# Splitting the transposed load of the quantised hidden tile into two halves, with the matching semaphore counts in the down projection

A Trainium2 kernel in raw Bass, reviewed for correctness before it was run.

## The reference

~~~python
import numpy as np
import jax
import jax.numpy as jnp
def _softmax(x, axis=-1):
    return jax.nn.softmax(x, axis=axis)
def _gelu(x):
    return jax.nn.gelu(x, approximate=True)
def _silu(x):
    return jax.nn.silu(x)
def _sigmoid(x):
    return jax.nn.sigmoid(x)
def _layernorm(x, axis=-1, eps=1e-05):
    m = jnp.mean(x, axis=axis, keepdims=True)
    v = jnp.var(x, axis=axis, keepdims=True)
    return (x - m) / jnp.sqrt(v + eps)
def _scatter_add(tgt, idx, src, axis=0):
    return tgt.at[idx].add(src)
def _segment_sum(src, seg, n):
    return jax.ops.segment_sum(src, seg, n)
kernel_name = 'mk_seq_postln_d1_jaxref_r4_80e6c5'
def setup_inputs(seed: int=0):
    np.random.seed(seed)
    _w = jnp.asarray
    def _L0_attn_setup():
        import jax, jax.numpy as jnp
        import numpy as np
        N_EMBD = 256
        N_HEAD = 16
        HEAD_SIZE = N_EMBD // N_HEAD
        B, T = (8, 1024)
        EPS = 0.001
        key = jax.random.key(seed)
        k1, k2, k3 = jax.random.split(key, 3)
        x = jax.random.normal(k1, (B, T, N_EMBD), dtype=jnp.float32)
        Wqkv = jax.random.normal(k2, (3 * N_EMBD, N_EMBD), dtype=jnp.float32) * 0.02
        bqkv = jnp.zeros((3 * N_EMBD,), dtype=jnp.float32)
        Wproj = jax.random.normal(k3, (N_EMBD, N_EMBD), dtype=jnp.float32) * 0.02
        bproj = jnp.zeros((N_EMBD,), dtype=jnp.float32)
        scale = jnp.asarray(1.0 / np.sqrt(HEAD_SIZE), dtype=jnp.float32)
        return {'x': x, 'Wqkv': Wqkv, 'bqkv': bqkv, 'Wproj': Wproj, 'bproj': bproj, 'scale': scale}
    _L0_attn_in = _L0_attn_setup()
    def _L0_ffn_setup():
        import jax, jax.numpy as jnp
        import numpy as np
        B, S, N_EMBD = (4, 1024, 256)
        HIDDEN = 4 * N_EMBD
        M_BITS_FC = 3
        M_BITS_PROJ = 3
        BLOCK_K = 32
        def block_quant(v, m_bits, bk):
            *lead, K = v.shape
            vb = v.reshape(*lead, K // bk, bk)
            amax = jnp.max(jnp.abs(vb), axis=-1, keepdims=True)
            tiny = jnp.asarray(2.0 ** (-126), v.dtype)
            e = jnp.floor(jnp.log2(jnp.maximum(amax, tiny)))
            scale = jnp.exp2(e - m_bits)
            q = jnp.round(vb / scale) * scale
            q = vb + jax.lax.stop_gradient(q - vb)
            return q.reshape(v.shape)
        def lowprec_linear(x, w, b, m_bits, bk):
            xq = block_quant(x, m_bits, bk)
            wq = block_quant(w, m_bits, bk)
            return jnp.einsum('bsk,nk->bsn', xq, wq) + b
        key = jax.random.key(seed)
        k0, k1, k2 = jax.random.split(key, 3)
        x = jax.random.normal(k0, (B, S, N_EMBD), jnp.float32)
        w_fc = jax.random.normal(k1, (HIDDEN, N_EMBD), jnp.float32) * (1.0 / np.sqrt(N_EMBD))
        b_fc = jnp.zeros((HIDDEN,), jnp.float32)
        w_proj = jax.random.normal(k2, (N_EMBD, HIDDEN), jnp.float32) * (1.0 / np.sqrt(HIDDEN))
        b_proj = jnp.zeros((N_EMBD,), jnp.float32)
        return {'x': x, 'w_fc': w_fc, 'b_fc': b_fc, 'w_proj': w_proj, 'b_proj': b_proj}
    _L0_ffn_in = _L0_ffn_setup()
    _d = {'L0_attn_x': _L0_attn_in['x'], 'L0_attn_Wqkv': _L0_attn_in['Wqkv'], 'L0_attn_bqkv': _L0_attn_in['bqkv'], 'L0_attn_Wproj': _L0_attn_in['Wproj'], 'L0_attn_bproj': _L0_attn_in['bproj'], 'L0_attn_scale': _L0_attn_in['scale'], 'L0_ffn_w_fc': _L0_ffn_in['w_fc'], 'L0_ffn_b_fc': _L0_ffn_in['b_fc'], 'L0_ffn_w_proj': _L0_ffn_in['w_proj'], 'L0_ffn_b_proj': _L0_ffn_in['b_proj']}
    _x0 = _d['L0_attn_x']
    _d['L0_attn_x'] = jax.random.normal(jax.random.fold_in(jax.random.key(seed), 1), (2, 2048, 256), dtype=_x0.dtype)
    del _x0
    return _d
def reference(L0_attn_x, L0_attn_Wqkv, L0_attn_bqkv, L0_attn_Wproj, L0_attn_bproj, L0_attn_scale, L0_ffn_w_fc, L0_ffn_b_fc, L0_ffn_w_proj, L0_ffn_b_proj):
    def _L0_attn_ref(x, Wqkv, bqkv, Wproj, bproj, scale):
        import jax, jax.numpy as jnp
        import numpy as np
        N_EMBD = 256
        N_HEAD = 16
        HEAD_SIZE = N_EMBD // N_HEAD
        B, T = (8, 1024)
        EPS = 0.001
        Bsz, Tlen, C = x.shape
        H, D = (N_HEAD, HEAD_SIZE)
        qkv = jnp.einsum('btc,ec->bte', x, Wqkv) + bqkv
        q, k, v = jnp.split(qkv, 3, axis=-1)
        q = q.reshape(Bsz, Tlen, H, D) * scale
        k = k.reshape(Bsz, Tlen, H, D) * scale
        v = v.reshape(Bsz, Tlen, H, D)
        q = jax.nn.elu(q) + 1.0
        k = jax.nn.elu(k) + 1.0
        kv = k * v
        k_cumsum = jnp.cumsum(k, axis=1)
        kv_cumsum = jnp.cumsum(kv, axis=1)
        denom = jnp.einsum('bthd,bthd->bth', q, k_cumsum)
        denom = jnp.clip(denom, EPS, None)[..., None]
        y = q * kv_cumsum / denom
        y = y.reshape(Bsz, Tlen, C)
        return jnp.einsum('btc,ec->bte', y, Wproj) + bproj
    def _L0_ffn_ref(x, w_fc, b_fc, w_proj, b_proj):
        import jax, jax.numpy as jnp
        import numpy as np
        B, S, N_EMBD = (4, 1024, 256)
        HIDDEN = 4 * N_EMBD
        M_BITS_FC = 3
        M_BITS_PROJ = 3
        BLOCK_K = 32
        def block_quant(v, m_bits, bk):
            *lead, K = v.shape
            vb = v.reshape(*lead, K // bk, bk)
            amax = jnp.max(jnp.abs(vb), axis=-1, keepdims=True)
            tiny = jnp.asarray(2.0 ** (-126), v.dtype)
            e = jnp.floor(jnp.log2(jnp.maximum(amax, tiny)))
            scale = jnp.exp2(e - m_bits)
            q = jnp.round(vb / scale) * scale
            q = vb + jax.lax.stop_gradient(q - vb)
            return q.reshape(v.shape)
        def lowprec_linear(x, w, b, m_bits, bk):
            xq = block_quant(x, m_bits, bk)
            wq = block_quant(w, m_bits, bk)
            return jnp.einsum('bsk,nk->bsn', xq, wq) + b
        h = lowprec_linear(x, w_fc, b_fc, M_BITS_FC, BLOCK_K)
        h = jax.nn.gelu(h, approximate=False)
        return lowprec_linear(h, w_proj, b_proj, M_BITS_PROJ, BLOCK_K)
    x = L0_attn_x
    x = _layernorm(x + _L0_attn_ref(x, L0_attn_Wqkv, L0_attn_bqkv, L0_attn_Wproj, L0_attn_bproj, L0_attn_scale), axis=-1)
    x = _layernorm(x + _L0_ffn_ref(x, L0_ffn_w_fc, L0_ffn_b_fc, L0_ffn_w_proj, L0_ffn_b_proj), axis=-1)
    return x
_drawn_inputs = setup_inputs
def setup_inputs(seed=0):
    import zlib
    import numpy as np
    out = dict(_drawn_inputs(seed))
    spreads = {'L0_attn_bqkv': (0.0, 0.1),
     'L0_attn_bproj': (0.0, 0.1),
     'L0_ffn_b_fc': (0.0, 0.1),
     'L0_ffn_b_proj': (0.0, 0.1)}
    factors = {'L0_attn_Wqkv': 4.485}
    for name, (base, spread) in spreads.items():
        noise = np.random.default_rng([zlib.crc32(name.encode()), seed]).standard_normal(out[name].shape)
        drawn = base * np.exp(spread * noise) if base else spread * noise
        out[name] = jnp.asarray(drawn.astype(out[name].dtype))
    for name, factor in factors.items():
        out[name] = (out[name] * factor).astype(out[name].dtype)
    return out
~~~

## The kernel before

This version passed the check below.

Parts that the change does not touch are left out, as marked.

~~~python
from contextlib import ExitStack
import concourse.bass as bass
from concourse import mybir
F32 = mybir.dt.float32
BF16 = mybir.dt.bfloat16
F16 = mybir.dt.float16
U32 = mybir.dt.uint32
U16 = mybir.dt.uint16
ALU = mybir.AluOpType
ACT = mybir.ActivationFunctionType
AX_X = mybir.AxisListType.X
P = 128
HEADS = 16
LN_EPS = 1e-5
DEN_EPS = 1e-3
BLOCK_K = 32
MANTISSA = 3
EXPONENT_BITS = 0x7F80
EXPONENT_WORD = EXPONENT_BITS << 16
F16_STEP = 2.0 ** -24
PRODUCT_STEP = (2.0 ** -MANTISSA / F16_STEP) ** 2
BIAS = 127
TO_GRID = (2 * BIAS + MANTISSA - 24) << 7
# ... lines 24 to 27 left out
def block_kernel(nc, x, Wqkv, bqkv, Wproj, bproj, scale, w_fc, b_fc, w_pr, b_pr, out):
    BATCH, T, C = x.shape
    HID = w_fc.shape[0]
    CC = C // P
    TILES = 4
    TOK = TILES * P
    ROUNDS = T // TOK
    CHUNKS = BATCH * ROUNDS
    E = 3 * C // P
    HC = HID // P
    HALF = HID // 2
    HD = C // HEADS
    HPC = P // HD
    XB = C // BLOCK_K
    HB = HID // BLOCK_K
    NB = (HID + 2 * C) // P
    WARM_UP = 20
    HT = 3
    ALL = slice(0, TILES)
    PAIR = (slice(0, 2), slice(2, 4))
    assert BATCH == 2 and CC == 2 and E == 6 and HALF == 512 and TOK == 512
    x_d = x.rearrange("b (r t p) c -> b r p t c", t=TILES, p=P)
    out_d = out.rearrange("b (r t p) c -> b r p t c", t=TILES, p=P)
    with ExitStack() as ctx:
        def sb(name, shape, dt=F32):
            return ctx.enter_context(nc.sbuf_tensor(name, shape, dt))
        def bank(name):
            return ctx.enter_context(nc.psum_tensor(name, [P, 512], F32))
        def sem(name):
            return ctx.enter_context(nc.semaphore(name))
# ... lines 58 to 67 left out
        w_fcT = sb("w_fcT", [P, CC, HID], BF16)
        w_prT = sb("w_prT", [P, HC, C], BF16)
        w_inv = sb("w_inv", [P, 2, HC * XB], BF16)
        w_pow = sb("w_pow", [P, 2, HC * XB, 2], BF16)
        bqkv_sb = sb("bqkv_sb", [P, E])
        zbias = sb("zbias", [P, 4])
# ... lines 74 to 106 left out
        h_round = sb("h_round", [P, 2, HID], F16)
        hq = sb("hq", [P, TILES, HID], BF16)
        hT = sb("hT", [P, HT, HC, P], BF16)
        r2 = sb("r2", [P, TILES, C])
        w_fc_sb = h[:, 0:2].rearrange("p t n -> p (t n)").rearrange("p (e c) -> p e c", c=C)
        w_pr_sb = h[:, 2:4]
        w_round = h_round[:, :, :].rearrange("p t n -> p (t n)")
        w_q = [hq[:, 2 * n:2 * n + 2].rearrange("p t n -> p (t n)") for n in range(2)]
        negmean2 = sb("negmean2", [P, TILES])
        vareps2 = sb("vareps2", [P, TILES])
# ... lines 117 to 126 left out
        x_amax = vbank[:, 136:136 + TILES * XB]
        w_amax = vbank[:, 168:168 + 2 * HC * XB].rearrange("p (n g) -> p n g", n=2)
        stats1, stats2 = (vbank[:, 296 + 24 * n:320 + 24 * n].rearrange("p (t s) -> p t s", t=TILES) for n in range(2))
        mv1, mv2 = (vbank[:, 344 + 8 * n:352 + 8 * n].rearrange("p (t s) -> p t s", s=2) for n in range(2))
# ... lines 131 to 147 left out
        s_bsplit, s_brow = sem("biases_split"), sem("bias_rows_ready")
        s_masks = sem("masks_ready")
        s_one = sem("one_ready")
        s_xT_ps = sem("xT_in_psum")
        s_xT = sem("xT_ready")
        s_qkv = [sem(f"{a}_in_psum") for a in "qkv"]
        s_z = [sem(f"{a}_activated") for a in "qk"]
        s_relu = [sem(f"{a}_relu_ready") for a in "qk"]
        s_f = [sem(f"{a}_feature_ready") for a in "qk"]
        s_kv = sem("kv_ready")
        s_ksum = sem("k_summed")
        s_kvsum = sem("kv_summed")
        s_qk = sem("qk_ready")
        s_num = sem("num_ready")
        s_den_ps = sem("den_in_psum")
        s_den = sem("den_clipped")
        s_rec = sem("rec_ready")
        s_recw = sem("rec_wide_ready")
        s_recb = sem("rec_broadcast")
        s_y = sem("y_ready")
        s_proj = sem("proj_in_psum")
        s_r1 = sem("residual1_ready")
        s_st1 = sem("stats1_ready")
        s_mv1 = sem("mean_var1_ready")
        s_ve1 = sem("vareps1_ready")
        s_rs1 = sem("rstd1_ready")
        s_sh1 = sem("shift1_ready")
        s_x1 = sem("x1_ready")
        s_xamax, s_xexp, s_xinv, s_xpow = sem("x_amax_done"), sem("x_exponent_done"), sem("x_grid_ready"), sem("x_power_ready")
        s_xround = sem("x_rounded")
        s_xq = sem("xq_ready")
        s_xqT = sem("xqT_ready")
        s_h_ps = sem("h_in_psum")
        s_h = sem("h_ready")
        s_hamax, s_hexp, s_hinv, s_hpow = sem("h_amax_done"), sem("h_exponent_done"), sem("h_grid_ready"), sem("h_power_ready")
        s_hround = sem("h_rounded")
        s_hq = sem("hq_ready")
        s_hT_ps, s_xqT_ps = sem("last_hT_in_psum"), sem("xqT_in_psum")
        s_table = sem("act_table_loaded")
        s_hT = [sem(f"hT_ready{slot}") for slot in range(HT)]
        s_down = sem("down_in_psum")
        s_r2 = sem("residual2_ready")
        s_st2 = sem("stats2_ready")
        s_mv2 = sem("mean_var2_ready")
        s_ve2 = sem("vareps2_ready")
        s_rs2 = sem("rstd2_ready")
        s_sh2 = sem("shift2_ready")
        s_o = sem("out_ready")
        s_o_last = sem("last_out_ready")
        block = ctx.enter_context(nc.Block())
        STEPS = 4
        @block.sync
        def _(sp):
            Wqkv_d = Wqkv.rearrange("(e p) c -> p e c", p=P)
            sp.dma_start(x_sb[:, 0], x_d[0, 0]).then_inc(s_x[0], 16)
            sp.dma_start(Wqkv_sb[:, 2:4], Wqkv_d[:, 2:4]).then_inc(s_wk, 16)
            sp.dma_start(Wqkv_sb[:, 0:2], Wqkv_d[:, 0:2]).then_inc(s_wq_in, 16)
            sp.dma_start(Wqkv_sb[:, 4:6], Wqkv_d[:, 4:6]).then_inc(s_wv, 16)
            sp.dma_start(w_fc_sb, w_fc.rearrange("(e p) c -> p e c", p=P)).then_inc(s_wfc, 16)
            sp.dma_start(w_pr_sb, w_pr.rearrange("(e p) c -> p e c", p=P)).then_inc(s_wpr, 16)
            sp.dma_start(x_sb[:, 1], x_d[1, 0]).then_inc(s_x[1], 16)
            def load_bias_rows():
                sp.wait_ge(s_bsplit, 5)
                sp.wait_ge(s_rows0, 1)
                for r in range(3):
                    sp.dma_start(bias_rows[r:r + 1, 0:HID], b_part[:, r, 0:HC]).then_inc(s_brow, 16)
                    sp.dma_start(bias_rows[r:r + 1, HID:HID + C], b_part[:, r, HC:HC + CC]).then_inc(s_brow, 16)
                    sp.dma_start(bias_rows[r:r + 1, HID + C:], b_part[:, r, HC + CC:]).then_inc(s_brow, 16)
            def load(n):
                wait(sp, s_r1, 2 * n - 2)
                sp.dma_start(x_sb[:, n % 2], x_d[n % 2, n // 2]).then_inc(s_x[n % 2], 16)
            def turn_xq(n):
                wait(sp, s_xq, n + 1)
                wait(sp, s_h_ps, 8 * n)
                sp.dma_start_transpose(xqT[:, :, :, :].rearrange("p t c n -> p (t c) n"),
                                       xq[:, :, :].rearrange("p t c -> p (t c)")).then_inc(s_xqT, 16)
            def turn_hq(n, t):
                wait(sp, s_hq, 4 * n + t + 1)
                wait(sp, s_down, 4 * n + t + 1 - HT)
                slot = (4 * n + t) % HT
                sp.dma_start_transpose(hT[:, slot], hq[:, t]).then_inc(s_hT[slot], 16)
            def store(n):
                wait(sp, s_o, n + 1)
                sp.dma_start(out_d[n % 2, n // 2], o_sb[:, :, :]).then_inc(s_out, 16)
            def store_half(n, g):
                for t in (2 * g, 2 * g + 1):
                    sp.wait_ge(s_o_last, t + 1)
                    sp.dma_start(out_d[n % 2, n // 2, :, t], o_sb[:, t]).then_inc(s_out, 16)
                if g == 1:
                    sp.wait_ge(s_out, 16 * (CHUNKS - 1 + TILES))
            load_bias_rows()
            load(2)
            turn_hq(0, 0)
            turn_hq(0, 1)
            turn_hq(0, 3)
            turn_hq(0, 2)
            load(3)
            turn_xq(1)
            turn_hq(1, 0)
            def step(s):
                n = s + 1
                turn_hq(n, 1)
                turn_hq(n, 2)
                n = s
                store(n)
                n = s + 4
                load(n)
                n = s + 1
                turn_hq(n, 3)
                n = s + 2
                turn_xq(n)
                turn_hq(n, 0)
            for s in range(STEPS):
                step(s)
            turn_hq(5, 1)
            turn_hq(5, 2)
            store(4)
            turn_hq(5, 3)
            turn_xq(6)
            turn_hq(6, 0)
            turn_hq(6, 1)
            turn_hq(6, 2)
            store(5)
            turn_hq(6, 3)
            store(6)
            store_half(7, 0)
            store_half(7, 1)
        @block.gpsimd
        def _(pool):
            nc.gpsimd.memset(ident[:, :], 0.0).then_inc(s_id, 1)
            pool.wait_ge(s_id, 1)
            nc.gpsimd.affine_select(out=ident[:, :], in_=ident[:, :], compare_op=ALU.not_equal, fill=1.0, base=0,
                                    pattern=[[-1, P]], channel_multiplier=1).then_inc(s_id, 1)
            nc.gpsimd.memset(minus_half[:, :], -0.5).then_inc(s_half, 1)
            pool.wait_ge(s_half, 1)
            def q_times_ksum(n, b, c):
                wait(pool, s_f[0], 2 * n + c + 1)
                wait(pool, s_ksum, 2 * n + c + 1)
                nc.gpsimd.tensor_tensor(qk[:, c], qf[:, c], ksum[:, b, c], ALU.mult).then_inc(s_qk, 1)
            def q_times_kvsum(n, b, c):
                wait(pool, s_kvsum, 2 * n + c + 1)
                nc.gpsimd.tensor_tensor(num[:, c], qf[:, c], kvsum[:, b, c], ALU.mult).then_inc(s_num, 1)
            def scale_shift(done, ts, vareps, rstd, negmean, shift, s_ve, s_rs, s_sh):
                wait(pool, s_ve, done)
                nc.gpsimd.tensor_tensor(rstd[:, ts], vareps[:, ts], minus_half[:, ts], ALU.pow).then_inc(s_rs, 1)
                wait(pool, s_rs, done)
                nc.gpsimd.tensor_tensor(shift[:, ts], negmean[:, ts], rstd[:, ts], ALU.mult).then_inc(s_sh, 1)
            def round_tiles(done, b, ts):
                groups = (ts.stop - ts.start) * XB
                wait(pool, s_xinv, done)
                nc.gpsimd.tensor_tensor(x_round[:, ts.start * C:ts.stop * C].rearrange("p (g j) -> p g j", j=BLOCK_K),
                                        x1[:, b, ts].rearrange("p t (g j) -> p (t g) j", j=BLOCK_K),
                                        x_inv[:, ts.start * XB:ts.stop * XB].unsqueeze(2).broadcast_to([P, groups, BLOCK_K]),
                                        ALU.mult).then_inc(s_xround, 1)
            def round_x(n, b):
                round_tiles(n + 1, b, ALL)
            def round_x_half(n, b, g):
                round_tiles(n + g + 1, b, PAIR[g])
            def round_h(S, t):
                wait(pool, s_hinv, 4 * S + t + 1)
                if t >= 2:
# ... lines 309 to 313 left out
            def round_w(n):
# ... lines 315 to 318 left out
                nc.gpsimd.tensor_tensor(w_round.rearrange("p (g j) -> p g j", j=BLOCK_K), w,
                                        w_inv[:, n].unsqueeze(2).broadcast_to([P, HC * XB, BLOCK_K]),
                                        ALU.mult).then_inc(s_w_round, 1)
            def scale_shift_1(n):
# ... lines 323 to 383 left out
            round_h(6, 1)
            round_h(6, 2)
            round_h(6, 3)
            scale_shift_1_half(7, 0)
            scale_shift_1_half(7, 1)
            round_x_half(7, 1, 0)
            round_x_half(7, 1, 1)
            scale_shift_2(6)
            round_h(7, 0)
            round_h(7, 1)
            round_h(7, 2)
            round_h(7, 3)
            scale_shift_2_half(7, 0)
            scale_shift_2_half(7, 1)
        @block.scalar
        def _(act):
            act.dma_start(scale_sb[:, :], scale.rearrange("(o c) -> o c", o=1).broadcast_to([P, 1])).then_inc(s_scale, 16)
            with nc.allow_non_contiguous_dma(reason="768 biases, once"):
                act.dma_start(bqkv_sb[:, :], bqkv.rearrange("(e p) -> p e", p=P)).then_inc(s_bqkv, 16)
            act.dma_start(b_cols[:, HC:HC + CC], bproj.rearrange("(p j) -> p j", p=P)).then_inc(s_bias, 16)
            act.dma_start(b_cols[:, HC + CC:], b_pr.rearrange("(p j) -> p j", p=P)).then_inc(s_bias, 16)
            act.dma_start(b_cols[:, 0:HC], b_fc.rearrange("(p j) -> p j", p=P)).then_inc(s_bias, 16)
            act.dma_start(Wproj_sb[:, :, :], Wproj.rearrange("(e p) c -> p e c", p=P)).then_inc(s_wproj, 16)
            def load_table():
                act.wait_ge(s_half, 1)
                nc.scalar.activation(table[:, :], minus_half[:, :], ACT.Exp).then_inc(s_table, 1)
            def copy_wqkT(part, ps):
                lo = (C, 0)[part]
                act.wait_ge(s_scale, 16)
                act.wait_ge(s_wT_ps, part + 1)
                nc.scalar.activation(WqkvT[:, :, lo:lo + C], ps[:, :].rearrange("p (c n) -> p c n", c=CC), ACT.Copy,
                                     scale=scale_sb[:, 0:1]).then_inc(s_wT, 1)
            def copy_wvT():
                act.wait_ge(s_wT_ps, 3)
                nc.scalar.copy(WqkvT[:, :, 2 * C:3 * C], bbank[0][:, :].rearrange("p (c n) -> p c n", c=CC)).then_inc(s_wT, 1)
            def copy_xT(n, c, ps):
                wait(act, s_xT_ps, 2 * n + c + 1)
                nc.scalar.copy(xT[:, c], ps[:, :]).then_inc(s_xT, 1)
            def activate(n, a, c, ps):
                row = CC * a + c
                if isinstance(n, int) and n == 0:
                    act.wait_ge(s_zb, 3)
                wait(act, s_qkv[a], 2 * n + c + 1)
                wait(act, s_f[a], 2 * n + c - 1)
                nc.scalar.activation(expz[:, a, c], ps[:, :], ACT.Relu, bias=zbias_neg[:, row:row + 1], scale=-1.0).then_inc(s_relu[a], 1)
                wait(act, s_relu[a], 2 * n + c + 1)
                nc.scalar.activation(expz[:, a, c], expz[:, a, c], ACT.Exp, scale=-1.0).then_inc(s_z[a], 1)
            def gelu(n, t, half):
                wait(act, s_h_ps, 8 * n + 2 * t + half + 1)
                nc.scalar.activation(h[:, t, half * HALF:(half + 1) * HALF], hbank[half][:, :], ACT.Gelu).then_inc(s_h, 1)
            def widen_rec(S):
                wait(act, s_rec, S + 1)
                nc.scalar.copy(rec_wide[:, :, :].rearrange("p t (h d) -> p (t h) d", d=HD),
                               rec[:, :, :].rearrange("p t h -> p (t h)").unsqueeze(2).broadcast_to([P, TILES * HEADS, HD])).then_inc(s_recw, 1)
            def normalise(dst, r, rstd, shift, s_done):
                for t in range(TILES):
                    last = nc.scalar.activation(dst[:, t], r[:, t], ACT.Identity, bias=shift[:, t:t + 1], scale=rstd[:, t:t + 1])
                last.then_inc(s_done, 1)
            def norm_2_half(n, g):
                wait(act, s_sh2, n + g + 1)
                wait(act, s_out, 16 * n)
                for t in (2 * g, 2 * g + 1):
                    nc.scalar.activation(o_sb[:, t], r2[:, t], ACT.Identity, bias=shift2[:, t:t + 1],
                                         scale=rstd2[:, t:t + 1]).then_inc(s_o_last, 1)
            def norm_1_half(n, b, g):
                wait(act, s_sh1, n + g + 1)
                for t in (2 * g, 2 * g + 1):
                    last = nc.scalar.activation(x1[:, b, t], r1[:, t], ACT.Identity, bias=shift1[:, t:t + 1], scale=rstd1[:, t:t + 1])
                last.then_inc(s_x1, 1)
            def copy_xqT_first(n):
                act.wait_ge(s_xqT_ps, 1)
                nc.scalar.copy(xqT[:, :, :, :].rearrange("p t c n -> p (t c n)").bitcast(U32), hbank[0][:, :].bitcast(U32)).then_inc(s_xqT, 16)
            def copy_xqT_half(n, g):
                act.wait_ge(s_xqT_ps, g + 2)
                nc.scalar.copy(xqT[:, 2 * g:2 * g + 2].rearrange("p t c n -> p (t c n)").bitcast(U32),
                               abank[g][:, 0:C].bitcast(U32)).then_inc(s_xqT, 16)
            def copy_hT(n, t):
                slot = (4 * n + t) % HT
                act.wait_ge(s_hT_ps, t + 1)
                wait(act, s_down, 4 * n + t + 1 - HT)
                nc.scalar.copy(hT[:, slot].rearrange("p c n -> p (c n)").bitcast(U32), abank[t % 2][:, :].bitcast(U32)).then_inc(s_hT[slot], 16)
            def norm_1(S, b):
                wait(act, s_sh1, S + 1)
                normalise(x1[:, b], r1, rstd1, shift1, s_x1)
            def norm_2(S):
                wait(act, s_sh2, S + 1)
                wait(act, s_out, 16 * S)
                normalise(o_sb, r2, rstd2, shift2, s_o)
            def copy_wprojT():
                act.wait_ge(s_wproj_ps, 1)
                nc.scalar.copy(WprojT[:, :, :], bbank[1][:, :].rearrange("p (c n) -> p c n", c=CC)).then_inc(s_wprojT, 1)
            def copy_w_fcT(half):
                act.wait_ge(s_w16_ps, half + 1)
                nc.scalar.copy(w_fcT[:, half].bitcast(U32), hbank[half][:, :].bitcast(U32)).then_inc(s_w16, 1)
            def copy_w_prT(half):
                act.wait_ge(s_w16_ps, half + 3)
                nc.scalar.copy(w_prT[:, half * 4:half * 4 + 4].rearrange("p c n -> p (c n)").bitcast(U32),
                               hbank[half][:, :].bitcast(U32)).then_inc(s_w16, 1)
            load_table()
            copy_xT(0, 0, abank[0])
            copy_wqkT(0, hbank[0])
            copy_xT(0, 1, abank[1])
            activate(0, 1, 0, abank[0])
            copy_wqkT(1, hbank[1])
            copy_wprojT()
            activate(0, 1, 1, abank[1])
            activate(0, 0, 0, hbank[0])
            copy_wvT()
            activate(0, 0, 1, hbank[1])
            widen_rec(0)
            copy_xT(1, 0, abank[0])
            copy_xT(1, 1, abank[1])
            activate(1, 1, 0, abank[0])
            activate(1, 0, 0, abank[1])
            norm_1(0, 0)
            copy_w_fcT(0)
            activate(1, 1, 1, abank[1])
            copy_w_fcT(1)
            activate(1, 0, 1, abank[0])
            copy_w_prT(0)
            copy_xqT_first(0)
            copy_w_prT(1)
            gelu(0, 0, 0)
            gelu(0, 0, 1)
            widen_rec(1)
            gelu(0, 1, 0)
            copy_xT(2, 0, abank[0])
            gelu(0, 1, 1)
            gelu(0, 2, 0)
            gelu(0, 2, 1)
            gelu(0, 3, 0)
            def step(s):
                n = s
                gelu(n, 3, 1)
                n = s + 2
                copy_xT(n, 1, abank[1])
                activate(n, 1, 0, abank[0])
                activate(n, 0, 0, abank[1])
                n = s + 1
                norm_1(n, n % 2)
                n = s + 2
                activate(n, 1, 1, abank[1])
                activate(n, 0, 1, abank[0])
                n = s + 1
                gelu(n, 0, 0)
                gelu(n, 0, 1)
                n = s + 2
                widen_rec(n)
                n = s + 1
                gelu(n, 1, 0)
                gelu(n, 1, 1)
                gelu(n, 2, 0)
                n = s + 3
                copy_xT(n, 0, abank[0])
                n = s + 1
                gelu(n, 2, 1)
                n = s
                norm_2(n)
                n = s + 1
                gelu(n, 3, 0)
            for s in range(STEPS):
# ... lines 545 to 599 left out
        def _(dve):
# ... lines 601 to 603 left out
            nc.vector.memset(kvsum[:, :, :, TOK - 1:TOK], 0.0)
            nc.vector.memset(bias_rows[:, :].bitcast(U32), 0).then_inc(s_rows0, 1)
            nc.vector.memset(ones_k[:, :], 1.0).then_inc(s_masks, 1)
            dve.wait_ge(s_id, 2)
# ... lines 608 to 633 left out
            def keep_exponents(amax, s_amax, s_exp, n):
                wait(dve, s_amax, n)
                nc.vector.tensor_scalar(amax.bitcast(U32), amax.bitcast(U32), EXPONENT_WORD, None, ALU.bitwise_and).then_inc(s_exp, 1)
            def paired_powers(exp, inv, pow2, s_exp, s_inv, s_pow, n):
                top = exp.bitcast(U16).rearrange("p (g o) -> p g o", o=2)[:, :, 1]
                wait(dve, s_exp, n)
                nc.vector.tensor_scalar(inv.bitcast(U16), top, -1.0, float(TO_GRID), ALU.mult, ALU.add).then_inc(s_inv, 1)
                nc.vector.tensor_scalar(pow2.bitcast(U32), top, float((1 << 16) + 1), None, ALU.mult).then_inc(s_pow, 1)
            def times_power(dst, src, pow2, groups):
                pairs = BLOCK_K // 2
# ... lines 644 to 646 left out
            def w_exponents(n):
# ... lines 648 to 650 left out
                nc.vector.tensor_reduce(w_amax[:, n], w, AX_X, ALU.max, apply_absolute_value=True).then_inc(s_w_amax, 1)
                powers(w_amax[:, n], w_pow[:, n], w_inv[:, n], HC * XB, s_w_amax, s_w_exp, s_w_inv, n + 1)
                dve.wait_ge(s_w_inv, n + 1)
                nc.vector.tensor_scalar(w_pow[:, n], w_pow[:, n], PRODUCT_STEP, None, ALU.mult).then_inc(s_w_pow, 1)
            def quantise_w(n):
                dve.wait_ge(s_w_round, n + 1)
                dve.wait_ge(s_w_pow, n + 1)
                times_power(w_q[n], w_round, w_pow[:, n], HC * XB).then_inc(s_wq, 1)
            def feature(n, a, c, ps):
                dst = (qf, kf)[a]
# ... lines 661 to 739 left out
            def quantise_h(S, t):
                wait(dve, s_hround, 4 * S + t + 1)
                wait(dve, s_hpow, 4 * S + t + 1)
                times_power(hq[:, t], h_round[:, t % 2], h_pow[:, t * HB:(t + 1) * HB].bitcast(BF16).rearrange("p (g o) -> p g o", o=2), HB).then_inc(s_hq, 1)
            def residual_2(S, b, t):
                if isinstance(S, int) and t == 0:
# ... lines 746 to 1022 left out
        def _(pe):
            pe.wait_ge(s_id, 2)
            for _ in range(WARM_UP):
                nc.tensor.transpose(dbank[:, 0:P], ident[:, :], ident[:, :])
            def transpose_wqk(part, ps):
                pe.wait_ge((s_wk, s_wq_in)[part], 16)
                for c in range(CC):
                    for e in range(2):
                        last = nc.tensor.transpose(ps[:, c * C + e * P:c * C + (e + 1) * P],
                                                   Wqkv_sb[:, (2, 0)[part] + e, c * P:(c + 1) * P], ident[:, :])
                last.then_inc(s_wT_ps, 1)
            def transpose_wv():
                pe.wait_ge(s_wv, 16)
                for c in range(CC):
                    for e in range(2):
                        last = nc.tensor.transpose(bbank[0][:, c * C + e * P:c * C + (e + 1) * P],
                                                   Wqkv_sb[:, 4 + e, c * P:(c + 1) * P], ident[:, :])
                last.then_inc(s_wT_ps, 1)
            def transpose_x(n, b, c, ps):
                wait(pe, s_x[b], 8 * (n - b) + 16)
                for t in range(TILES):
                    last = nc.tensor.transpose(ps[:, t * P:(t + 1) * P], x_sb[:, b, t, c * P:(c + 1) * P], ident[:, :])
                last.then_inc(s_xT_ps, 1)
            def project(n, a, c, ps):
                if isinstance(n, int) and n == 0:
                    pe.wait_ge(s_wT, (2, 1, 3)[a])
                wait(pe, s_xT, 2 * n + 2)
                e = CC * a + c
                for k in range(CC):
                    last = nc.tensor.matmul(ps[:, :], WqkvT[:, k, e * P:(e + 1) * P], xT[:, k], start=(k == 0), stop=(k == CC - 1))
                last.then_inc(s_qkv[a], 1)
            def denominators(n):
                if isinstance(n, int) and n == 0:
                    pe.wait_ge(s_masks, 3)
                wait(pe, s_qk, 2 * n + 2)
                for t in range(TILES):
                    for c in range(CC):
                        at = t * HEADS + c * HPC
                        last = nc.tensor.matmul(den_ps[:, at:at + HPC], qk[:, c, t * P:(t + 1) * P], headmask[:, :],
                                                start=True, stop=True)
                last.then_inc(s_den_ps, 1)
            def transpose_rec(n, c):
                wait(pe, s_recw, n + 1)
                for t in range(TILES):
                    last = nc.tensor.transpose(bbank[1 - c][:, t * P:(t + 1) * P], rec_wide[:, t, c * P:(c + 1) * P], ident[:, :])
                last.then_inc(s_recb, 1)
            def project_out(n, g):
                if isinstance(n, int) and n == 0:
                    pe.wait_ge(s_wprojT, 1)
                    pe.wait_ge(s_brow, 9 * 16)
                wait(pe, s_y, 2 * n + 2)
                for t in (2 * g, 2 * g + 1):
                    dst = bbank[1 - g][:, (t % 2) * C:(t % 2 + 1) * C]
                    nc.tensor.matmul(dst, ones_k[:, :], bias_rows[:, HID:HID + C], start=True, stop=False)
                    for c in range(CC):
                        last = nc.tensor.matmul(dst, y[:, c, t * P:(t + 1) * P], WprojT[:, c], start=False, stop=(c == CC - 1))
                last.then_inc(s_proj, 1)
            def transpose_xq_first(n):
                pe.wait_ge(s_xq, 1)
                ps = hbank[0][:, :].bitcast(BF16)
                for t in range(TILES):
                    for c in range(CC):
                        at = (t * CC + c) * P
                        last = nc.tensor.transpose(ps[:, at:at + P], xq[:, t, c * P:(c + 1) * P], ident16[:, :])
                last.then_inc(s_xqT_ps, 1)
            def transpose_xq_half(n, g):
                pe.wait_ge(s_xq, n + g + 1)
                ps = abank[g][:, :].bitcast(BF16)
                for t in (0, 1):
                    for c in range(CC):
                        at = (t * CC + c) * P
                        last = nc.tensor.transpose(ps[:, at:at + P], xq[:, 2 * g + t, c * P:(c + 1) * P], ident16[:, :])
                last.then_inc(s_xqT_ps, 1)
            def transpose_hq(n, t):
                pe.wait_ge(s_hq, 4 * n + t + 1)
                ps = abank[t % 2][:, :].bitcast(BF16)
                for c in range(HC):
                    last = nc.tensor.transpose(ps[:, c * P:(c + 1) * P], hq[:, t, c * P:(c + 1) * P], ident16[:, :])
                last.then_inc(s_hT_ps, 1)
            def up(n, t, half):
                if isinstance(n, int) and n == 0:
                    pe.wait_ge(s_w16, 2)
                    pe.wait_ge(s_brow, 9 * 16)
                wait(pe, s_xqT, 16 * n + (32 if n == CHUNKS - 1 and t >= 2 else 16))
                cols = slice(half * HALF, (half + 1) * HALF)
                nc.tensor.matmul(hbank[half][:, :], ones_k[:, :], bias_rows[:, cols], start=True, stop=False)
                for c in range(CC):
                    last = nc.tensor.matmul(hbank[half][:, :], xqT[:, t, c], w_fcT[:, c, cols],
                                            start=False, stop=(c == CC - 1))
                last.then_inc(s_h_ps, 1)
            def down(n, t):
                nc.tensor.matmul(down_ps, ones_k[:, :], bias_rows[:, HID + C:], start=True, stop=False)
                slot = (4 * n + t) % HT
                wait(pe, s_hT[slot], 16 * ((4 * n + t) // HT + 1))
                for c in range(HC):
                    last = nc.tensor.matmul(down_ps, hT[:, slot, c], w_prT[:, c], start=False, stop=(c == HC - 1))
                last.then_inc(s_down, 1)
            def transpose_wproj():
                pe.wait_ge(s_wproj, 16)
                for c in range(CC):
                    for e in range(CC):
                        last = nc.tensor.transpose(bbank[1][:, c * C + e * P:c * C + (e + 1) * P], Wproj_sb[:, e, c * P:(c + 1) * P], ident[:, :])
                last.then_inc(s_wproj_ps, 1)
            def transpose_w_fc(c):
                pe.wait_ge(s_masks, 3)
                pe.wait_ge(s_wq, 1)
                ps = hbank[c][:, :].bitcast(BF16)
                for e in range(HC):
                    last = nc.tensor.transpose(ps[:, e * P:(e + 1) * P], w_q[0][:, e * C + c * P:e * C + (c + 1) * P], ident16[:, :])
                last.then_inc(s_w16_ps, 1)
            def transpose_w_pr(half):
                pe.wait_ge(s_wq, 2)
                ps = hbank[half][:, :].bitcast(BF16)
                for n in range(4):
                    for e in range(CC):
                        hc = half * 4 + n
                        last = nc.tensor.transpose(ps[:, n * C + e * P:n * C + (e + 1) * P], w_q[1][:, e * HID + hc * P:e * HID + (hc + 1) * P], ident16[:, :])
                last.then_inc(s_w16_ps, 1)
            transpose_x(0, 0, 0, abank[0])
            transpose_wqk(0, hbank[0])
            transpose_x(0, 0, 1, abank[1])
            transpose_wqk(1, hbank[1])
            project(0, 1, 0, abank[0])
            transpose_wproj()
            project(0, 1, 1, abank[1])
            pe.wait_ge(s_wT, 2)
            project(0, 0, 0, hbank[0])
            transpose_wv()
            project(0, 0, 1, hbank[1])
            project(0, 2, 0, bbank[1])
            project(0, 2, 1, dbank)
            denominators(0)
            transpose_x(1, 1, 0, abank[0])
            transpose_x(1, 1, 1, abank[1])
            transpose_rec(0, 0)
            transpose_rec(0, 1)
            project(1, 1, 0, abank[0])
            project_out(0, 0)
            project_out(0, 1)
            project(1, 0, 0, abank[1])
            transpose_w_fc(0)
            transpose_w_fc(1)
            pe.wait_ge(s_f[1], 3)
            project(1, 2, 0, abank[0])
            pe.wait_ge(s_f[0], 3)
            project(1, 1, 1, abank[1])
            pe.wait_ge(s_kv, 3)
            project(1, 0, 1, abank[0])
            pe.wait_ge(s_w16, 1)
            transpose_w_pr(0)
            pe.wait_ge(s_f[1], 4)
            project(1, 2, 1, abank[1])
            pe.wait_ge(s_w16, 3)
            transpose_xq_first(0)
            transpose_w_pr(1)
            pe.wait_ge(s_f[0], 4)
            transpose_x(2, 0, 0, abank[0])
            up(0, 0, 0)
            denominators(1)
            pe.wait_ge(s_w16, 4)
            up(0, 0, 1)
            pe.wait_ge(s_kv, 4)
            transpose_x(2, 0, 1, abank[1])
            pe.wait_ge(s_h, 1)
            up(0, 1, 0)
            pe.wait_ge(s_h, 2)
            up(0, 1, 1)
            transpose_rec(1, 0)
            pe.wait_ge(s_h, 3)
            up(0, 2, 0)
            transpose_rec(1, 1)
            pe.wait_ge(s_h, 4)
            up(0, 2, 1)
            pe.wait_ge(s_h, 5)
            up(0, 3, 0)
            project_out(1, 0)
# ... lines 1199 to 1375 left out
_INS = ['L0_attn_x', 'L0_attn_Wqkv', 'L0_attn_bqkv', 'L0_attn_Wproj', 'L0_attn_bproj', 'L0_attn_scale',
        'L0_ffn_w_fc', 'L0_ffn_b_fc', 'L0_ffn_w_proj', 'L0_ffn_b_proj']
def kernel(**inputs):
# ... lines 1379 to 1384 left out
    for name in _INS:
# ... lines 1386 to 1389 left out
        args.append(nc.dram_tensor(f"in_{name}_dram", a.shape, _mybir.dt.from_np(a.dtype), kind="ExternalInput").ap())
    shape = inputs['L0_attn_x'].shape
    args.append(nc.dram_tensor("out_dram", shape, _mybir.dt.float32, kind="ExternalOutput").ap())
# ... lines 1393 to 1396 left out
~~~

## The change

The down projection of the feed-forward block used to wait until a whole 128x1024 hidden tile had been turned by one DMA transpose. This version turns each tile in two halves of four 128-column blocks, so TensorE can start the first four accumulating matmuls while the second half is still moving. Each half adds 16 to the slot's semaphore, so a tile is now worth 32. `down` waits for 16 before block 0 and for 32 before block 4, and the ScalarE copy that serves the last chunk adds 32 at once.

~~~diff
--- before.py
+++ after.py
@@ -224,9 +224,11 @@
             def turn_hq(n, t):
                 wait(sp, s_hq, 4 * n + t + 1)
                 wait(sp, s_down, 4 * n + t + 1 - HT)
                 slot = (4 * n + t) % HT
-                sp.dma_start_transpose(hT[:, slot], hq[:, t]).then_inc(s_hT[slot], 16)
+                for part in (0, 1):
+                    sp.dma_start_transpose(hT[:, slot, part * HC // 2:(part + 1) * HC // 2],
+                                           hq[:, t, part * HALF:(part + 1) * HALF]).then_inc(s_hT[slot], 16)
             def store(n):
                 wait(sp, s_o, n + 1)
                 sp.dma_start(out_d[n % 2, n // 2], o_sb[:, :, :]).then_inc(s_out, 16)
             def store_half(n, g):
@@ -460,9 +462,9 @@
             def copy_hT(n, t):
                 slot = (4 * n + t) % HT
                 act.wait_ge(s_hT_ps, t + 1)
                 wait(act, s_down, 4 * n + t + 1 - HT)
-                nc.scalar.copy(hT[:, slot].rearrange("p c n -> p (c n)").bitcast(U32), abank[t % 2][:, :].bitcast(U32)).then_inc(s_hT[slot], 16)
+                nc.scalar.copy(hT[:, slot].rearrange("p c n -> p (c n)").bitcast(U32), abank[t % 2][:, :].bitcast(U32)).then_inc(s_hT[slot], 32)
             def norm_1(S, b):
                 wait(act, s_sh1, S + 1)
                 normalise(x1[:, b], r1, rstd1, shift1, s_x1)
             def norm_2(S):
@@ -1112,10 +1114,11 @@
                 last.then_inc(s_h_ps, 1)
             def down(n, t):
                 nc.tensor.matmul(down_ps, ones_k[:, :], bias_rows[:, HID + C:], start=True, stop=False)
                 slot = (4 * n + t) % HT
-                wait(pe, s_hT[slot], 16 * ((4 * n + t) // HT + 1))
                 for c in range(HC):
+                    if c % (HC // 2) == 0:
+                        wait(pe, s_hT[slot], 32 * ((4 * n + t) // HT) + (16 if c == 0 else 32))
                     last = nc.tensor.matmul(down_ps, hT[:, slot, c], w_prT[:, c], start=False, stop=(c == HC - 1))
                 last.then_inc(s_down, 1)
             def transpose_wproj():
                 pe.wait_ge(s_wproj, 16)
~~~

## The check

The check is the build for the chip, then a run in the instruction-level simulator with its race detector on. The run must end, and the outputs must be finite and agree with the reference within bounds. The ways it can end:

A. it passes
B. a data race: two accesses to the same memory (SBUF, PSUM or DRAM) that nothing orders, a PSUM bank conflict among them
C. a semaphore race: a wait that different increments can meet, or an increment or clear that is not ordered with a wait and can change what the wait sees
D. deadlock or hang: instructions wait on each other for ever, whether the build finds the cycle, the simulator stops, or the run times out
E. NaN or inf turns up in an output or on the way
F. wrong values: finite, but they differ from the reference by more than the check allows
G. a read of memory that was never written or still holds another tile's data, or an access out of bounds
H. the build refuses the kernel: no space, an operand or instruction that the hardware rules do not allow, or a check of the builder such as low-precision accumulation
I. the chip stops the program with an error

## The review, before the run

**Shapes and layout.** With `HC = 8`, `part * HC // 2` gives 0 and 4, and the upper bounds give 4 and 8. The destination is `hT[:, slot, 0:4]` or `[4:8]`, which is [128, 4, 128]. The source is `hq[:, t, 0:512]` or `[512:1024]`, because the kernel asserts `HALF == 512`. Block c still holds columns c*128 to c*128+127, so the layout is unchanged. The dtype is bf16 and the transposes stay on the SP queue, as before. Safe.

**Totals.** Tile i = 4n+t uses slot i % 3 and is that slot's use number i // 3. Earlier uses leave 32*(i // 3). For i = 28 (n=7, t=0) the slot is 1, and tiles 1, 4, ..., 25 have left 9*32 = 288. `copy_hT` adds 32 to reach 320, which meets the waits for 304 and 320. All chunk-7 tiles go through `copy_hT`, since SP's last `turn_hq` call is `turn_hq(6, 3)`. No wait is short of increments, so no deadlock comes from the counts.

**Slot reuse.** `turn_hq` waits `wait(sp, s_down, 4 * n + t + 1 - HT)`. `s_down` is incremented by the c=7 matmul, which follows the wait for 32. Both halves of the previous use have therefore landed and been read before the slot is rewritten. The base value 32*(i // 3) is firm at each reuse.

**Reuse of hq.** The shown part of `quantise_h` has no wait on the transposes. Any ordering through `s_down` still covers both halves, because `s_down` follows the full count. The risk is the same as in the version that passed.

**PSUM.** The bias matmul already opened the `down_ps` group before the wait. A second wait inside the group changes neither start/stop flags nor banks. Safe.

**Numerics.** The products and their order are the same.

**The first-half wait.** This place deserves the least trust. `turn_hq` issues two transposes back to back with nothing between them, and both end in `.then_inc(s_hT[slot], 16)`. PE then waits for 32*(i // 3) + 16 and reads `hT[:, slot, 0:4]`.

That threshold is an intermediate value of a semaphore on which two DMAs are in flight. The Trainium skill's page "DMA: Bandwidth & Descriptors" says a DMA's 16 is made of up to sixteen separate increments from engines that finish independently. It also says completion is not FIFO per issuing engine, and it warns against a shared semaphore for exactly this kind of wait.

For tile 0, the wait for 16 can be met by 16 from part 0, by 16 from part 1, or by a mix such as 12 and 4. In the latter two cases matmuls c=0..3 read blocks that part 0 is still writing. Issue order on SP does not fix which increments are counted. The second wait, for 32, is sound because it needs everything.

The rest of the kernel avoids this pattern. The three `Wqkv` loads on the same queue have `s_wk`, `s_wq_in` and `s_wv`. `s_x` is split by batch and `s_hT` by slot. The nine bias-row DMAs share `s_brow`, but the consumers shown wait for the full `9 * 16`. `s_xqT` is waited on at 16 and then 32 in the last chunk, but those increments come from two ScalarE copies in program order, not from concurrent DMAs.

A detector that follows semaphore increments should report the wait that either DMA can meet. If it looked only at memory, the same fault would appear as a PE read of `hT` unordered with part 0's write. The change passes only if the simulator treats DMAs of one queue as completing in order.

**Left open.** Some code is not shown. Another wait on `s_hT` with the old multiples of 16 could exist there, but the visible consumers are only `down`. Slot totals now exceed 300, and nothing shown limits that.

Chances: A 12%, B 7%, C 75%, D 1%, E 0.5%, F 1.5%, G 1%, H 1.5%, I 0.5%.

Forecast: C.

## The result

The version failed with a semaphore race.

~~~text
SemaphoreRace: PE (I-2335) waits for semaphore $180 hT_ready0 >= 16, which can be met by SP (I-73) (incremented it to 16) and also by SP (I-74) (incremented it to 32): on hardware the wait may pass after either.
~~~

## The repair

A later version passed the same check. Against the failing version:

~~~diff
--- before.py
+++ after.py
@@ -178,19 +178,19 @@
         s_xq = sem("xq_ready")
         s_xqT = sem("xqT_ready")
         s_h_ps = sem("h_in_psum")
         s_h = sem("h_ready")
         s_hamax, s_hexp, s_hinv, s_hpow = sem("h_amax_done"), sem("h_exponent_done"), sem("h_grid_ready"), sem("h_power_ready")
         s_hround = sem("h_rounded")
         s_hq = sem("hq_ready")
         s_hT_ps, s_xqT_ps = sem("last_hT_in_psum"), sem("xqT_in_psum")
         s_table = sem("act_table_loaded")
-        s_hT = [sem(f"hT_ready{slot}") for slot in range(HT)]
+        s_hT = [[sem(f"hT_ready{part}{slot}") for slot in range(HT)] for part in range(2)]
         s_down = sem("down_in_psum")
         s_r2 = sem("residual2_ready")
         s_st2 = sem("stats2_ready")
         s_mv2 = sem("mean_var2_ready")
         s_ve2 = sem("vareps2_ready")
         s_rs2 = sem("rstd2_ready")
         s_sh2 = sem("shift2_ready")
         s_o = sem("out_ready")
         s_o_last = sem("last_out_ready")
@@ -221,19 +221,19 @@
                 wait(sp, s_h_ps, 8 * n)
                 sp.dma_start_transpose(xqT[:, :, :, :].rearrange("p t c n -> p (t c) n"),
                                        xq[:, :, :].rearrange("p t c -> p (t c)")).then_inc(s_xqT, 16)
             def turn_hq(n, t):
                 wait(sp, s_hq, 4 * n + t + 1)
                 wait(sp, s_down, 4 * n + t + 1 - HT)
                 slot = (4 * n + t) % HT
                 for part in (0, 1):
                     sp.dma_start_transpose(hT[:, slot, part * HC // 2:(part + 1) * HC // 2],
-                                           hq[:, t, part * HALF:(part + 1) * HALF]).then_inc(s_hT[slot], 16)
+                                           hq[:, t, part * HALF:(part + 1) * HALF]).then_inc(s_hT[part][slot], 16)
             def store(n):
                 wait(sp, s_o, n + 1)
                 sp.dma_start(out_d[n % 2, n // 2], o_sb[:, :, :]).then_inc(s_out, 16)
             def store_half(n, g):
                 for t in (2 * g, 2 * g + 1):
                     sp.wait_ge(s_o_last, t + 1)
                     sp.dma_start(out_d[n % 2, n // 2, :, t], o_sb[:, t]).then_inc(s_out, 16)
                 if g == 1:
                     sp.wait_ge(s_out, 16 * (CHUNKS - 1 + TILES))
@@ -457,19 +457,21 @@
                 nc.scalar.copy(xqT[:, :, :, :].rearrange("p t c n -> p (t c n)").bitcast(U32), hbank[0][:, :].bitcast(U32)).then_inc(s_xqT, 16)
             def copy_xqT_half(n, g):
                 act.wait_ge(s_xqT_ps, g + 2)
                 nc.scalar.copy(xqT[:, 2 * g:2 * g + 2].rearrange("p t c n -> p (t c n)").bitcast(U32),
                                abank[g][:, 0:C].bitcast(U32)).then_inc(s_xqT, 16)
             def copy_hT(n, t):
                 slot = (4 * n + t) % HT
                 act.wait_ge(s_hT_ps, t + 1)
                 wait(act, s_down, 4 * n + t + 1 - HT)
-                nc.scalar.copy(hT[:, slot].rearrange("p c n -> p (c n)").bitcast(U32), abank[t % 2][:, :].bitcast(U32)).then_inc(s_hT[slot], 32)
+                for part in (0, 1):
+                    nc.scalar.copy(hT[:, slot, part * HC // 2:(part + 1) * HC // 2].rearrange("p c n -> p (c n)").bitcast(U32),
+                                   abank[t % 2][:, part * C:(part + 1) * C].bitcast(U32)).then_inc(s_hT[part][slot], 16)
             def norm_1(S, b):
                 wait(act, s_sh1, S + 1)
                 normalise(x1[:, b], r1, rstd1, shift1, s_x1)
             def norm_2(S):
                 wait(act, s_sh2, S + 1)
                 wait(act, s_out, 16 * S)
                 normalise(o_sb, r2, rstd2, shift2, s_o)
             def copy_wprojT():
                 act.wait_ge(s_wproj_ps, 1)
@@ -1111,19 +1113,19 @@
                 for c in range(CC):
                     last = nc.tensor.matmul(hbank[half][:, :], xqT[:, t, c], w_fcT[:, c, cols],
                                             start=False, stop=(c == CC - 1))
                 last.then_inc(s_h_ps, 1)
             def down(n, t):
                 nc.tensor.matmul(down_ps, ones_k[:, :], bias_rows[:, HID + C:], start=True, stop=False)
                 slot = (4 * n + t) % HT
                 for c in range(HC):
                     if c % (HC // 2) == 0:
-                        wait(pe, s_hT[slot], 32 * ((4 * n + t) // HT) + (16 if c == 0 else 32))
+                        wait(pe, s_hT[c // (HC // 2)][slot], 16 * ((4 * n + t) // HT + 1))
                     last = nc.tensor.matmul(down_ps, hT[:, slot, c], w_prT[:, c], start=False, stop=(c == HC - 1))
                 last.then_inc(s_down, 1)
             def transpose_wproj():
                 pe.wait_ge(s_wproj, 16)
                 for c in range(CC):
                     for e in range(CC):
                         last = nc.tensor.transpose(bbank[1][:, c * C + e * P:c * C + (e + 1) * P], Wproj_sb[:, e, c * P:(c + 1) * P], ident[:, :])
                 last.then_inc(s_wproj_ps, 1)
             def transpose_w_fc(c):
~~~

## Why

**The fault.** `turn_hq` issues two transposes with no wait between them, and both add to the same semaphore:

`for part in (0, 1):` ... `.then_inc(s_hT[slot], 16)`

`down` then waits part-way through that total:

`wait(pe, s_hT[slot], 32 * ((4 * n + t) // HT) + (16 if c == 0 else 32))`

**The trip in the message.** The semaphore is `hT_ready0`, so slot 0, and the threshold is 16. The first-half threshold is 32*(i // 3) + 16 for tile i = 4n+t, so 16 means i // 3 = 0. With slot i % 3 = 0 that leaves only i = 0. PE (I-2335) is therefore the c = 0 wait of `down(0, 0)`.

The next tile in slot 0 is i = 3. Its `turn_hq(0, 3)` first waits for `s_down` to reach 3 + 1 - 3 = 1, which happens only after `down(0, 0)`. The increments to 16 and to 32 are thus both tile 0's: SP (I-73) and SP (I-74) are its two halves.

Both can be in flight when PE waits. In the simulated run I-73 brought the count to 16 and I-74 to 32. Nothing fixes that order, so the tool says the wait can be met by either. PE wants "blocks 0 to 3 have landed", but a count of 16 says only that increments summing to 16 have arrived from the two transfers.

The same shape recurs for every tile turned by SP, i = 0 to 27 (chunks 0 to 6); the message names one. Chunk 7 is not turned by SP. There the ScalarE copy adds 32 in a single increment, so one instruction meets both waits. The wait for 32 is sound as well, since it needs both halves.

**The repair.**
- `s_hT = [[sem(f"hT_ready{part}{slot}") ...` gives each half its own semaphore per slot.
- `.then_inc(s_hT[part][slot], 16)` in `turn_hq` sends each half's increment to its own counter.
- `wait(pe, s_hT[c // (HC // 2)][slot], 16 * ((4 * n + t) // HT + 1))` waits on the counter of the half about to be read.

Each threshold now has one producer. The next increment of the same counter comes from tile i + 3, which waits for `s_down` to reach i + 1. That is signalled by the last matmul of `down` for tile i, after both waits. This is a cure: reaching the count now means that this half has landed.

The change in `copy_hT` did not remove a fault, but it must follow. Both counters need 16 for chunk 7's tiles, so the copy becomes two, each incrementing one counter. Its columns fit: `C` = 256 words of 4 bytes hold 512 bf16 values, four blocks of 128. No other line changed.

A smaller alternative is to wait for the full 32 before c = 0. It gives up the early start. Not run.

**Not settled.** No values from the failing version are shown, so whether its output was wrong in the simulator is unknown. Whether the split saves time is not shown either.

## On a chip

It would probably do harm: the Trainium skill's page "DMA: Bandwidth & Descriptors" says a DMA's 16 is made up of separate engine completions, that completion is not FIFO per issuing engine, and that two DMAs in flight on one semaphore have let a wait pass over stale data on trn2. Here the first four matmuls could then read blocks of `hT` that part 0 had not finished writing, giving wrong sums with no error. No chip run of this kernel is shown.

## The review in hindsight

The review was right, in letter and in place. The deciding step was to ask what a count of 16 proves while two DMAs that both add 16 are in flight: "For tile 0, the wait for 16 can be met by 16 from part 0, by 16 from part 1, or by a mix such as 12 and 4." The tool's message names that wait and those two increments. Showing that slot reuse and totals were sound first left this one line to carry the risk.

One sentence stands but can be read too loosely: "The change passes only if the simulator treats DMAs of one queue as completing in order." The message shows the increments arriving in issue order, 16 and then 32, and the check still refused. The detector judges which increments could meet the wait, not the order that one run happened to take.

The review left open whether another wait on `s_hT` existed outside the printed lines. The repair makes that unlikely. It turned `s_hT` into a nested list and changed only `turn_hq`, `copy_hT` and `down`, and it passed.

## What to carry to other kernels

When one DMA is split into several so that a consumer can start early, give each piece its own semaphore. A wait for part of a shared total does not say which piece has landed, even when the pieces were issued in order from one queue. A wait for the whole total needs every piece, as the `9 * 16` wait on the bias rows in this kernel does; check as well that no later DMA can add to the same semaphore while one of those pieces is still in flight. When a semaphore is split, also change every other producer that feeds it, such as a copy that stands in for the DMA on the last trip.
